# A change to a kernel

A Trainium2 kernel in raw Bass. Each change is traced through the code before it is run; then its result is given, and at the end why.

## The inputs

From the reference program:

~~~python
kernel_name = 'mk_metaformer_d1_conv_nchw1024_r4_504821'
~~~

The reference program's inputs, by name, type and shape:

~~~text
x: float32 [8, 256, 16, 16]
L0_conv_w1: float32 [8, 8]
L0_conv_b1: float32 [8]
L0_conv_gn_gamma: float32 [8]
L0_conv_gn_beta: float32 [8]
L0_conv_w_dw: float32 [8, 1, 3, 3]
L0_conv_b_dw: float32 [8]
L0_conv_w_pw: float32 [8, 8]
L0_conv_b_pw: float32 [8]
L0_conv_w_fp: float32 [8, 8]
L0_conv_b_fp: float32 [8]
L0_ffn_Wg: float32 [256, 8]
L0_ffn_W1: float32 [8, 256, 1024]
L0_ffn_b1: float32 [8, 1024]
L0_ffn_W2: float32 [8, 1024, 256]
L0_ffn_b2: float32 [8, 256]
~~~

## The kernel

This version passes the check below. Parts that the changes do not touch are left out, as marked.

~~~python
from contextlib import ExitStack
import numpy as np
import concourse.bass as bass
from concourse import mybir
ALU = mybir.AluOpType
ACT = mybir.ActivationFunctionType
AX_X = mybir.AxisListType.X
F32 = mybir.dt.float32
F16 = mybir.dt.float16
I32 = mybir.dt.int32
U32 = mybir.dt.uint32
U8 = mybir.dt.uint8
P = 128
B, C, H, W = 8, 256, 16, 16
PX = H * W
NTOK = B * PX
NBLK = NTOK // P
CG = 8
HALVES = C // P
NT = B * HALVES
PAD = H + 2
KW = W // 2 + 1
NF = H * KW
NMIX = 2 * NF + H + W
TAPS = 3
E, F, TOP_K = 8, 1024, 2
DC, FC = C // P, F // P
SLOTS_MOST = NTOK * TOP_K
TILES = SLOTS_MOST // P + E - 1
TCOL = TILES + 1
TROWS = NTOK + P
EPS_C, EPS_G = 1e-6, 1e-5
XS, WS, HS, GS = 64.0, 256.0, 16.0, 16384.0
LOW = -3e38
PIECE = DC * F
EXPERT = 4 * PIECE
EARLY = 4
FIRST = SLOTS_MOST // P // E
QUARTERS = 4
NQ = E * QUARTERS
QF = F * DC // 2
NSTG = 4
QUARTERS_FIRST = QUARTERS
QUARTERS_AHEAD = QUARTERS
UNROLL = 4
LEAD = 3
NBIAS = 4
SCALES_BEHIND = 5
MULTIPLES = 1.5 * P * 2 ** 23
DVE_GATES = 12
POOL_PADS = 6
TINY = 1e-30
def _columns(widths):
    at, out = 0, {}
    for name, n in widths:
        out[name] = slice(at, at + n)
        at += n
    return out, at
CONST, NCONST = _columns([("ident", P), ("blocks", P), ("resize", H), ("own", CG),
                          ("tiles", TCOL), ("before", E * E), ("steps", NBLK), ("token", NBLK), ("rev", E),
                          ("spare", 1), ("minusrow", 1), ("spread", P), ("dft", DC * NMIX)])
C16, NC16 = _columns([("ident", P), ("earlier", P), ("ones", P), ("bias", P), ("iota", P), ("tiles", TCOL)])
PAR, NPAR = _columns([("w1", CG), ("wpw", CG), ("wdw", 9), ("b1", 1), ("gamma", 1), ("beta", 1),
                      ("bdw", 1), ("bpw", 1), ("bfp", 1), ("betarow", CG), ("wfp", CG * CG),
                      ("bpwrow", P), ("wg", HALVES * E), ("b1e", E * FC)])
def build(nc, x_tok, const, const16, params, w1, w2, b2, out):
    with ExitStack() as ctx:
        def sb(name, shape, dt=F32):
            return ctx.enter_context(nc.sbuf_tensor(name, shape, dt))
        def sem(name):
            return ctx.enter_context(nc.semaphore(name))
        xn_rows = nc.dram_tensor("xn_rows", [TROWS, C], F32, kind="Internal").ap()
        wbytes = sb("wt", [P, 2 * (E * EXPERT + NSTG * 2 * QF)], U8)
        wt = wbytes[:, :].bitcast(F16)
        late = wt[:, EARLY * EXPERT:].bitcast(F32)
# ... lines 76 to 89 left out
        fb = sb("fb", [P, 6144])
# ... lines 91 to 93 left out
        b2t = sb("b2t", [P, NBIAS, C])
        b1t = sb("b1t", [P, NBIAS, FC])
        perm = sb("perm", [P, E], U32)
        def view(at, n, dt=F32):
            v = fb[:, at:at + n]
            return v if dt is F32 else v.bitcast(dt)
# ... lines 100 to 106 left out
        def place(n, at, size):
            return wt[:, n * EXPERT + at:n * EXPERT + at + size]
# ... lines 109 to 113 left out
        xg = view(0, UNROLL * C).rearrange("p (s n) -> p s n", s=UNROLL)
        xT = view(1024, 512, F16).rearrange("p (s n) -> p s n", s=2)
        hid = view(1536, 2 * F).rearrange("p (s n) -> p s n", s=2)
        hhi = view(3584, F, F16).rearrange("p (s n) -> p s n", s=2)
        hlo = view(4608, F, F16).rearrange("p (s n) -> p s n", s=2)
        yb = view(5632, 2 * C).rearrange("p (s n) -> p s n", s=2)
        bn6 = sb("bn6", [P, NBLK, 6])
# ... lines 121 to 125 left out
        scrap = sb("scrap", [P, 1])
# ... lines 127 to 145 left out
        s2c = sb("s2c", [P, NT])
# ... lines 147 to 156 left out
        sel16 = sb("sel16", [P, NBLK, E], F16)
        cnt = sb("cnt", [P, E])
        tcnt = sb("tcnt", [P, 3, E])
        slot = sb("slot", [P, NBLK, E])
        pick, picked = [late[:, at:at + 2 * NBLK * E].rearrange("p (a k e) -> p a k e", a=2, k=NBLK) for at in (2880, 3136)]
        psum_pick = sb("picked", [P, 2, 2, NBLK])
        shift64 = sb("shift64", [P, NBLK])
        place16 = sb("place16", [P, 4, 2, NBLK], F16)
        tok16 = sb("tok16", [P, NBLK], F16)
        texpf = late[:, 2560:2560 + TCOL * E].rearrange("p (i e) -> p i e", e=E)
        texpc = sb("texpc", [P, TCOL])
        texp = sb("texp", [P, TCOL], I32)
        idx = sb("idx", [P, TCOL], I32)
        gates = sb("gates", [P, TCOL])
        found = sb("found", [P, TCOL])
        ps = ctx.enter_context(nc.psum_tensor("ps", [P, 8, 512], F32))
        QB, WB = [6, 7], [0, 1]
        xT_ps = ps[:, 0, 0:256]
        def h_ps(s):
            return ps[:, 1 + 2 * s:3 + 2 * s, :].rearrange("p b n -> p (b n)")
        def y_ps(s):
            return ps[:, 5 + s, :]
# ... lines 179 to 188 left out
        lo_done = sem("lo_done")
        dve_step = sem("dve_step")
# ... lines 191 to 228 left out
        xThi_done = sem("xThi_done")
# ... lines 230 to 237 left out
        table_done = sem("table_done")
        spare_zero = sem("spare_zero")
        g_in = [sem(f"g_in{i}") for i in range(UNROLL)]
        add_out = sem("add_out")
        xT_mm = sem("xT_mm")
        xT_done = sem("xT_done")
        l1_mm = sem("l1_mm")
        gelu_done = sem("gelu_done")
        hhi_done = sem("hhi_done")
        h_done = sem("h_done")
        ylo_done = sem("ylo_done")
        l2_mm = sem("l2_mm")
        y_done = sem("y_done")
        def quarter(h, part):
            at, q = h // QUARTERS * EXPERT, h % QUARTERS
            if q < DC:
                return wt[:, at + part * PIECE + q * F:at + part * PIECE + (q + 1) * F]
            at += 2 * PIECE + (q - DC) * 2 * QF
            return wt[:, at:at + 2 * QF].rearrange("p (f v d) -> p f v d", v=2, d=C)[:, :, part, :]
        def quarters_at(n):
            if n == 0:
                return range(0)
            return range(QUARTERS if n == 1 else n + QUARTERS_AHEAD, min(n + QUARTERS_AHEAD + 1, NQ))
        def slot_of(u):
            return u if u < 4 else u % 2
        def staged(h):
            piece = stg[:, h % NSTG, :]
            return piece if h % QUARTERS < DC else piece.rearrange("p (f d) -> p f d", d=C)
        w1_dram = w1.rearrange("e (c p) f -> e p c f", p=P)
        w2_dram = w2.rearrange("e (c p) d -> e p c d", p=P)
        out_rows = out[0:NTOK, :].rearrange("(k p) c -> p k c", p=P)
        xn_dram = xn_rows[0:NTOK, :].rearrange("(k p) c -> p k c", p=P)
        x_dram = x_tok.rearrange("(k p) c -> p k c", p=P)
        col = lambda name, k=0: par[:, PAR[name].start + k:PAR[name].start + k + 1]
        cc = lambda name: cst[:, CONST[name]]
# ... lines 273 to 275 left out
        def _(sp):
# ... lines 277 to 286 left out
            def load(h):
                if h % QUARTERS == 0:
                    sp.reg_load(expert, perm[0:1, h // QUARTERS:h // QUARTERS + 1].bitcast(I32))
                e = sp.snap(expert, min_val=0, max_val=E - 1)
                if h >= NSTG:
                    sp.wait_ge(lo_done, h - NSTG + 1)
                q = h % QUARTERS
                if q < DC:
                    src = w1_dram[bass.ds(e, 1), :, q, :].rearrange("e p f -> (e p) f")
                else:
                    n = FC // 2
                    src = w2_dram[bass.ds(e, 1), :, (q - DC) * n:(q - DC + 1) * n, :].rearrange("e p c d -> (e p) c d")
                sp.dma_start(staged(h), src).then_inc(stg_in[h % NSTG], 16)
            tile_place, tile_expert = sp.alloc_register("tile_place"), sp.alloc_register("tile_expert")
            def biases(i):
                sp.reg_load(tile_place, texp[0:1, i:i + 1])
                at = sp.snap(tile_place, min_val=0, max_val=E - 1)
                sp.reg_load(tile_expert, perm[0:1, bass.ds(at, 1)].bitcast(I32))
                e = sp.snap(tile_expert, min_val=0, max_val=E - 1)
                if i >= NBIAS:
                    sp.wait_ge(y_done, i - NBIAS + 1)
                sp.dma_start(b1t[:, i % NBIAS, :], params[:, bass.ds(e * FC + PAR["b1e"].start, FC)])\
                    .then_inc(bias_in[i % NBIAS], 16)
                sp.dma_start(b2t[:, i % NBIAS, :], b2[0:1, bass.ds(e * C, C)].broadcast_to([P, C]))\
                    .then_inc(bias_in[i % NBIAS], 16)
            def rows_out(b):
                sp.wait_ge(xn_done, 2 * b + 2)
                sp.dma_start(xn_dram[:, 2 * b:2 * b + 2, :], xn[:, 2 * b:2 * b + 2, :]).then_inc(xn_out, 16)
            for b in range(B):
                sp.wait_ge(t_done, b + 1)
                sp.dma_start(out_rows[:, 2 * b:2 * b + 2, :], xt[:, 2 * b:2 * b + 2, :]).then_inc(t_out, 16)
                if b == B - 2:
                    for early in range(B - 1):
                        rows_out(early)
            sp.wait_ge(perm_done, 1)
            for h in range(NSTG):
                load(h)
            rows_out(B - 1)
            sp.wait_ge(table_done, 2)
            for i in range(NBIAS):
                biases(i)
            for h in range(NSTG, NSTG + QUARTERS_FIRST):
                load(h)
            for n in range(1, TILES):
                if n + NBIAS - 1 < TILES:
# ... lines 332 to 337 left out
        def _(pool):
# ... lines 339 to 345 left out
            def scales(b):
                at = slice(2 * b, 2 * b + 2)
                pool.wait_ge(var_t, b + 1)
                g.tensor_scalar(shift64[:, at], tmv[:, at, 0], -1.0, None, ALU.mult)
                g.tensor_scalar(trs64[:, at], tmv[:, at, 1], EPS_G, 1.0 / XS ** 2, ALU.add, ALU.mult).then_inc(pool_step, 1)
                pool.wait_ge(pool_step, 2 * b + 1)
                g.tensor_tensor(out=trs64[:, at], in0=trs64[:, at], in1=minus_half[:, at], op=ALU.pow)\
                    .then_inc(pool_step, 1)
                pool.wait_ge(pool_step, 2 * b + 2)
                g.tensor_tensor(out=shift64[:, at], in0=shift64[:, at], in1=trs64[:, at], op=ALU.mult).then_inc(trs_done, 1)
# ... lines 356 to 391 left out
            def gather(i):
                g = i % UNROLL
                if i >= UNROLL:
                    pool.wait_ge(xT_mm, i - (UNROLL - 1))
                nc.gpsimd.indirect_dma_start(
                    out=xg[:, g, :], out_offset=None, in_=xn_rows,
                    in_offset=bass.IndirectOffsetOnAxis(ap=idx[:, i:i + 1].bitcast(U32), axis=0),
                ).then_inc(g_in[g], 16)
            def add(i):
                if i > 0:
                    pool.wait_ge(add_out, 16 * i)
                pool.wait_ge(y_done, i + 1)
                nc.gpsimd.indirect_dma_start(
                    out=out, out_offset=bass.IndirectOffsetOnAxis(ap=idx[:, i:i + 1].bitcast(U32), axis=0),
                    in_=yb[:, i % 2, :], in_offset=None, compute_op=ALU.add).then_inc(add_out, 16)
            for i in range(LEAD):
                gather(i)
            for i in range(TILES + LEAD):
# ... lines 410 to 414 left out
        def _(act):
            def split_hi(h):
                act.wait_ge(stg_in[h % NSTG], 16 * (h // NSTG + 1))
                nc.scalar.activation(quarter(h, 0), staged(h), ACT.Copy, scale=WS).then_inc(hi_done, 1)
            def deviation(dst, var, eps, done):
                nc.scalar.activation(dst, var, ACT.Sqrt, bias=eps[:, 0:1]).then_inc(done, 1)
# ... lines 421 to 443 left out
            def shift(u):
                act.wait_ge(taps_mm, u + 1)
                if u >= 4:
                    act.wait_ge(map_done, u - 3 if u < 6 else u - 1)
                for r in range(TAPS):
                    q = slice(32 * r, 32 * r + 32)
                    src, dst, n = max(r - 1, 0), max(1 - r, 0), H - abs(r - 1)
                    a = nc.scalar.activation(
                        shifted[slot_of(u)][q, :].rearrange("p (t h w) -> p t h w", t=2, w=W)[:, :, dst:dst + n, :],
                        ps[q, QB[u % 2], :].rearrange("p (t h w) -> p t h w", t=2, w=W)[:, :, src:src + n, :],
                        ACT.Copy)
                a.then_inc(shift_done, 1)
# ... lines 456 to 471 left out
            def sigmoids(u):
                act.wait_ge(map_done, u + 1)
                for t in (2 * u, 2 * u + 1):
                    if t == 0:
                        act.wait_ge(coef_done, 5)
                    if t >= 2:
                        act.wait_ge(z_done, t - 1)
                    nc.scalar.activation(sig[:, t % 2, :], ps[:, WB[u % 2], (t % 2) * PX:(t % 2 + 1) * PX],
                                         ACT.Sigmoid, bias=bias[:, t:t + 1]).then_inc(sig_done, 1)
            def rows(b):
                act.wait_ge(trs_done, b + 1)
                for k in (2 * b, 2 * b + 1):
                    nc.scalar.activation(xn[:, k, :], xt[:, k, :], ACT.Identity, bias=shift64[:, k:k + 1],
                                         scale=trs64[:, k:k + 1]).then_inc(xn_done, 1)
            def turned_hi(n):
                act.wait_ge(xT_mm, n + 1)
                if n >= 2:
                    act.wait_ge(l1_mm, n - 1)
                nc.scalar.activation(xT[:, n % 2, 0:C], xT_ps, ACT.Copy).then_inc(xThi_done, 1)
            for u in range(B):
                sigmoids(u)
                if u in (0, 1, 4, 5):
# ... lines 494 to 504 left out
            for n in range(TILES):
# ... lines 506 to 508 left out
                for h in quarters_at(n):
                    if h == 3 * QUARTERS:
                        act.wait_ge(table_mm, 2)
                    split_hi(h)
                act.wait_ge(bias_in[n % NBIAS], 32 * (n // NBIAS + 1))
                act.wait_ge(l1_mm, n + 1)
                if n >= 2:
                    act.wait_ge(h_done, n - 1)
                for f in range(FC):
                    a = nc.scalar.activation(hid[:, s, f * P:(f + 1) * P], h_ps(s)[:, f * P:(f + 1) * P],
                                             ACT.Gelu_apprx_tanh, bias=b1t[:, n % NBIAS, f:f + 1],
                                             scale=1.0 / (XS * WS))
                a.then_inc(gelu_done, 1)
        @block.tensor
        def _(pe):
# ... lines 524 to 531 left out
            def x_logits(b):
                if b == 0:
                    pe.wait_ge(small_ready, 2)
                pe.wait_ge(tr_copied, b + 1)
                for k in range(2):
                    o = (2 * b + k) * E
                    for a in range(HALVES):
                        m = pe.matmul(ps[:, 7, o:o + E], xc[:, b % 2, a * PX + k * P:a * PX + (k + 1) * P],
                                      wgc[:, a, :], start=(b == 0 and k == 0 and a == 0), stop=(a == HALVES - 1),
                                      skip_group_check=True)
                if b == B - 1:
                    m.then_inc(x_logit_mm, 1)
# ... lines 544 to 569 left out
            def taps(u):
                if u >= 2:
                    pe.wait_ge(shift_done, u - 1)
                for k in range(TAPS):
                    m = pe.matmul(ps[0:96, QB[u % 2], :], tapw[:, k, :],
                                  xln_pad[:, 2 * u:2 * u + 2, 1:1 + H, k:k + W],
                                  start=(k == 0), stop=(k == TAPS - 1))
                m.then_inc(taps_mm, 1)
# ... lines 578 to 640 left out
            def table(v, n, bank):
                for k in range(2 * NBLK):
                    if k % NBLK == 0:
                        pe.wait_ge(hot_done, k // NBLK + 1 if v == 1 else 3)
                    m = pe.matmul(ps[:, bank, 0:n * TCOL], hot[:, k, :], pay[:, k, v:v + n, :].rearrange("p v i -> p (v i)"),
                                  start=(k == 0), stop=(k == 2 * NBLK - 1))
                m.then_inc(table_mm, 1)
            table(1, 1, 7)
            for k in range(24):
                pe.matmul(ps[:, 3, :], c16[:, C16["ones"]], c16[:, 0:512], start=True, stop=True)
            pe.wait_ge(table_done, 2)
            def turn(n):
                g = n % UNROLL
                pe.wait_ge(g_in[g], 16 * (n // UNROLL) + 16)
                for c in range(DC):
                    m = pe.transpose(xT_ps[:, c * P:(c + 1) * P], xg[:, g, c * P:(c + 1) * P], ident)
                m.then_inc(xT_mm, 1)
            expert = [pe.alloc_register(f"expert{n}") for n in range(UNROLL)]
            def load_expert(n):
                pe.reg_load(expert[n % UNROLL], texp[0:1, n:n + 1])
            def piece(e, at, n):
                return wbytes[:, bass.ds(e * (2 * EXPERT) + 2 * at, 2 * n)].bitcast(F16)
            def step(n):
                s = n % 2
                one, two = n < TILES, n >= 2
                if n % FIRST == 0 and n < FIRST * E:
                    pe.wait_ge(lo_done, QUARTERS * (n // FIRST) + DC)
                if n % FIRST == 2 and n < FIRST * E:
                    pe.wait_ge(lo_done, QUARTERS * (n // FIRST + 1))
                if one:
                    e1 = pe.snap(expert[n % UNROLL], min_val=0, max_val=E - 1)
                if two:
                    e2 = pe.snap(expert[(n - 2) % UNROLL], min_val=0, max_val=E - 1)
                if n == 2:
                    pe.wait_ge(h_done, 1)
                if one:
                    pe.wait_ge(xT_done, n + 1)
                else:
                    pe.wait_ge(h_done, n - 1)
                for f in range(FC):
                    for c in range(DC if one else 0):
                        pe.lower_ap(piece(e1, c * F + f * P + P - 1, 1))
                        pe.lower_ap(piece(e1, PIECE + c * F + f * P + P - 1, 1))
                    if two:
                        pe.lower_ap(piece(e2, 2 * PIECE + f * 2 * C, 2 * C))
                    for c in range(DC if one else 0):
                        dst = h_ps(s)[:, f * P:(f + 1) * P]
                        hi = piece(e1, c * F + f * P, P)
                        lo = piece(e1, PIECE + c * F + f * P, P)
                        pe.matmul(dst, hi, xT[:, s, c * P:(c + 1) * P], start=(c == 0 and f % 4 == 0), stop=False,
                                  skip_group_check=True)
                        pe.matmul(dst, hi, xT[:, s, (2 + c) * P:(3 + c) * P], start=False, stop=False,
                                  skip_group_check=True)
                        m = pe.matmul(dst, lo, xT[:, s, c * P:(c + 1) * P], start=False, stop=(c == DC - 1),
                                      skip_group_check=True)
                        if (f, c) == (FC - 1, DC - 1):
                            m.then_inc(l1_mm, 1)
                    if two:
                        w = piece(e2, 2 * PIECE + f * 2 * C, 2 * C)
                        hi = piece(e2, 2 * PIECE + f * 2 * C, C)
                        pe.matmul(y_ps(s), hhi[:, s, f * P:(f + 1) * P], w, start=(f == 0), stop=False)
                        m = pe.matmul(y_ps(s)[:, 0:C], hlo[:, s, f * P:(f + 1) * P], hi, start=False,
                                      stop=(f == FC - 1))
                        if f == FC - 1:
                            m.then_inc(l2_mm, 1)
                    if f == 1 and n + 1 < TILES:
                        turn(n + 1)
                    if f == FC // 2 and n + 1 < TILES:
                        load_expert(n + 1)
# ... lines 710 to 716 left out
        def _(dve):
            v = nc.vector
            steps = [0]
            def link(ins):
                steps[0] += 1
                ins.then_inc(dve_step, 1)
                dve.wait_ge(dve_step, steps[0])
            def split_lo(h):
                dve.wait_ge(hi_done, h + 1)
                v.scalar_tensor_tensor(out=quarter(h, 1), in0=staged(h), scalar=WS, in1=quarter(h, 0),
                                       op0=ALU.mult, op1=ALU.subtract).then_inc(lo_done, 1)
            def diag(dst, row):
                return v.tensor_tensor(out=dst.rearrange("p (g c) -> p g c", c=CG),
                                       in0=cc("blocks").rearrange("p (g c) -> p g c", c=CG),
                                       in1=row.unsqueeze(1).broadcast_to([P, P // CG, CG]), op=ALU.mult)
            v.memset(eps_c, EPS_C)
            v.memset(eps_g, EPS_G).then_inc(eps_set, 1)
            v.memset(ones_row[:, :], 1.0)
            v.memset(w1d[:, :], 1.0 / C).then_inc(small_ready, 1)
            def stats_c(b):
                if b % 2 == 0:
                    dve.wait_ge(x_in[b // 2], 16)
                for k in (2 * b, 2 * b + 1):
                    ins = v.bn_stats(bn6[:, k, :], xt[:, k, :])
                link(ins)
                for k in (2 * b, 2 * b + 1):
                    ins = v.bn_aggr(mv[:, k, :], bn6[:, k, :])
                ins.then_inc(var_c, 1)
            def norm_c(b):
                dve.wait_ge(dev_c, b + 1)
                link(v.reciprocal(rstd[:, 2 * b:2 * b + 2], dev[:, 2 * b:2 * b + 2]))
                for k in (2 * b, 2 * b + 1):
                    ins = v.tensor_scalar(xln_tok[:, k, :], xt[:, k, :], mv[:, k, 0:1], rstd[:, k:k + 1],
                                          ALU.subtract, ALU.mult)
                ins.then_inc(ln_done, 1)
            def power(t):
                dve.wait_ge(sq_done, t + 1)
                if t == 0:
                    dve.wait_ge(spare_set, 32)
                v.scalar_tensor_tensor(out=mag[:, t, :], in0=sq[:, t % 2, 0:NF], scalar=TINY, in1=sq[:, t % 2, NF:2 * NF],
                                       op0=ALU.max, op1=ALU.add).then_inc(mag_done, 1)
# ... lines 758 to 830 left out
            def gate(t):
                dve.wait_ge(gate_row, t + 1)
                gv = gated[:, t].rearrange("p (h w) -> p h w", w=W)
                v.tensor_tensor(out=gv, in0=gv, in1=sg[:, t, H:H + W].unsqueeze(1).broadcast_to([P, H, W]),
                                op=ALU.mult).then_inc(gated_done, 1)
# ... lines 836 to 870 left out
            def weigh(t):
                if t >= 4:
                    dve.wait_ge(map_done, t // 2 - 1)
                v.tensor_scalar(coefw[:, t % 4, :], cc("blocks"), coef[:, t:t + 1], None, ALU.mult).then_inc(coef_done, 1)
# ... lines 875 to 882 left out
            def apply_gate(t):
                dve.wait_ge(sig_done, t + 1)
                v.tensor_tensor(out=z[:, t, :].rearrange("p (h w) -> p h w", w=W), in0=inner(t, 1)[:, 0],
                                in1=sig[:, t % 2, :].rearrange("p (h w) -> p h w", w=W), op=ALU.mult).then_inc(z_done, 1)
            def add_x(b):
                dve.wait_ge(zt_done, b + 1)
                v.tensor_tensor(out=xt[:, 2 * b:2 * b + 2, :], in0=ps[:, 2 + b % 2, :].rearrange("p (k c) -> p k c", c=C),
                                in1=xt[:, 2 * b:2 * b + 2, :], op=ALU.add).then_inc(t_done, 1)
            def stats_t(b):
                dve.wait_ge(t_done, b + 1)
                for k in (2 * b, 2 * b + 1):
                    ins = v.bn_stats(bn6[:, k, :], xt[:, k, :])
                link(ins)
                for k in (2 * b, 2 * b + 1):
                    ins = v.bn_aggr(tmv[:, k, :], bn6[:, k, :])
                ins.then_inc(var_t, 1)
# ... lines 899 to 927 left out
            stats_t(B - 1)
            dve.wait_ge(prefix_mm, 1)
            over = view(2176, E * NBLK).rearrange("p (e k) -> p e k", k=NBLK)
            link(v.tensor_tensor(out=over, in0=ps[:, 5, NBLK * E:(NBLK + 1) * E].unsqueeze(2).broadcast_to([P, E, NBLK]),
                                 in1=cc("steps").unsqueeze(1).broadcast_to([P, E, NBLK]), op=ALU.is_gt))
            link(v.tensor_reduce(out=tcnt[:, 0, :], in_=over, axis=AX_X, op=ALU.add))
            link(v.scalar_tensor_tensor(out=key, in0=tcnt[:, 0, :], scalar=float(E), in1=cc("rev"),
                                        op0=ALU.mult, op1=ALU.add))
            ahead = bn6[:, :, :].rearrange("p k a -> p (k a)")[:, 0:E * E].rearrange("p (e j) -> p e j", j=E)
            link(v.tensor_tensor(out=ahead, in0=key.unsqueeze(1).broadcast_to([P, E, E]),
                                 in1=key.unsqueeze(2).broadcast_to([P, E, E]), op=ALU.is_gt))
            low = view(2176 + E * NBLK, E * E).rearrange("p (e j) -> p e j", j=E)
            v.max(out=key_top, in_=key).then_inc(dve_step, 1)
            steps[0] += 1
            link(v.scalar_tensor_tensor(out=low, in0=ahead, scalar=float(P),
                                        in1=tcnt[:, 0, :].unsqueeze(1).broadcast_to([P, E, E]), op0=ALU.mult, op1=ALU.mult))
            v.max_index(out=perm[:, :], in_max=key_top, in_values=key).then_inc(perm_done, 1)
            link(v.tensor_reduce(out=tcnt[:, 1, :], in_=low, axis=AX_X, op=ALU.add))
            link(v.tensor_tensor(out=slot[:, :, :], in0=ps[:, 5, 0:NBLK * E].rearrange("p (k e) -> p k e", e=E),
                                 in1=tcnt[:, 1, :].unsqueeze(1).broadcast_to([P, NBLK, E]), op=ALU.add))
            def choose(dst, src):
                link(v.tensor_tensor(out=picked, in0=pick, in1=src.unsqueeze(1).broadcast_to([P, TOP_K, NBLK, E]),
                                     op=ALU.mult))
                link(v.tensor_reduce(out=dst, in_=picked, axis=AX_X, op=ALU.add))
# ... lines 952 to 968 left out
                dve.wait_ge(pay_done, 1)
                v.tensor_tensor(out=pay[:, half, 1, :], in0=pay[:, half, 0, :], in1=over_tiles(tok16[:, :], NBLK),
                                op=ALU.mult).then_inc(hot_done, 1)
            link(v.scalar_tensor_tensor(out=tcnt[:, 2, :], in0=tcnt[:, 1, :], scalar=1.0 / P, in1=tcnt[:, 0, :],
                                        op0=ALU.mult, op1=ALU.add))
            dve.wait_ge(trs_done, B)
            v.tensor_tensor(out=lg[:, :, :], in0=lg[:, :, :], in1=trs64[:, :].unsqueeze(2).broadcast_to([P, NBLK, E]),
                            op=ALU.mult).then_inc(logit_done, 1)
            dve.wait_ge(table_mm, 1)
            link(v.scalar_tensor_tensor(out=found[:, :], in0=ps[:, 7, 0:TCOL], scalar=0.0,
                                        in1=cc("minusrow").broadcast_to([P, TCOL]), op0=ALU.is_lt, op1=ALU.mult))
            v.scalar_tensor_tensor(out=idx[:, :], in0=ps[:, 7, 0:TCOL], scalar=cc("spare"), in1=found[:, :],
                                   op0=ALU.add, op1=ALU.add).then_inc(table_done, 1)
            link(v.tensor_tensor(out=texpf[:, :, :], in0=cc("tiles").unsqueeze(2).broadcast_to([P, TCOL, E]),
                                 in1=tcnt[:, 2, :].unsqueeze(1).broadcast_to([P, TCOL, E]), op=ALU.is_ge))
            link(v.tensor_reduce(out=texpc[:, :], in_=texpf[:, :, :], axis=AX_X, op=ALU.add))
            v.tensor_scalar(texp[:, :], texpc[:, :], float(E - 1), None, ALU.min).then_inc(table_done, 1)
            def rows_T(n):
                dve.wait_ge(xThi_done, n + 1)
                at = xT[:, n % 2, :]
                v.tensor_tensor(out=at[:, C:2 * C], in0=xT_ps, in1=at[:, 0:C], op=ALU.subtract).then_inc(xT_done, 1)
            def gate_pay():
                for n in (2, 3):
                    ins = v.tensor_tensor(out=pay[:, :, n, :], in0=pay[:, :, 0, :],
                                          in1=over_tiles(flat(place16[:, n]), 2 * NBLK), op=ALU.mult)
                ins.then_inc(hot_done, 1)
# ... lines 995 to 1001 left out
            link(v.tensor_scalar(place16[:, 2], psum_pick[:, 1], GS, None, ALU.mult))
            link(v.scalar_tensor_tensor(out=place16[:, 3], in0=psum_pick[:, 1], scalar=GS, in1=place16[:, 2],
                                        op0=ALU.mult, op1=ALU.subtract))
            rows_T(2)
            def halves(n):
                s = n % 2
                dve.wait_ge(gelu_done, n + 1)
                if n >= 2:
                    dve.wait_ge(l2_mm, n - 1)
                v.tensor_scalar(hhi[:, s, :], hid[:, s, :], HS, None, ALU.mult).then_inc(hhi_done, 1)
                dve.wait_ge(hhi_done, n + 1)
                v.scalar_tensor_tensor(out=hlo[:, s, :], in0=hid[:, s, :], scalar=HS, in1=hhi[:, s, :],
                                       op0=ALU.mult, op1=ALU.subtract).then_inc(h_done, 1)
            def scaled(n):
                s = n % 2
                dve.wait_ge(l2_mm, n + 1)
                dve.wait_ge(bias_in[n % NBIAS], 32 * (n // NBIAS + 1))
                if n >= 2:
                    dve.wait_ge(add_out, 16 * n - 16)
                v.scalar_tensor_tensor(out=yb[:, s, :], in0=b2t[:, n % NBIAS, :], scalar=WS * HS, in1=y_ps(s)[:, C:2 * C],
                                       op0=ALU.mult, op1=ALU.add).then_inc(ylo_done, 1)
                dve.wait_ge(ylo_done, n + 1)
                v.tensor_tensor_reduce(out=yb[:, s, :], in0=y_ps(s)[:, 0:C], in1=yb[:, s, :], scale=gates[:, n:n + 1],
                                       scalar=0.0, op0=ALU.add, op1=ALU.add, accum_out=s2c[:, 0:1]).then_inc(y_done, 1)
            for n in range(1, TILES + 2):
                if n <= TILES:
                    halves(n - 1)
# ... lines 1029 to 1042 left out
def _constants():
# ... lines 1044 to 1048 left out
    lo = np.floor(pos).astype(int)
# ... lines 1050 to 1053 left out
    c[:, CONST["own"]] = p[:, None] % CG == np.arange(CG)
    c[:, CONST["tiles"]] = np.arange(TCOL)
    c[:, CONST["before"]] = (np.arange(E)[None, :] < np.arange(E)[:, None]).ravel()
    c[:, CONST["steps"]] = P * np.arange(NBLK)
    c[:, CONST["token"]] = P * np.arange(NBLK)[None, :] + p[:, None] - NTOK
    c[:, CONST["rev"]] = E - np.arange(E)
    c[:, CONST["minusrow"]] = -p[:, None]
# ... lines 1061 to 1077 left out
    h[:, C16["tiles"]] = np.arange(TCOL)
    return c, h
def kernel(**inputs):
# ... lines 1081 to 1087 left out
    par[:, PAR["w1"]] = np.tile(g["w1"].T, (n, 1))
    par[:, PAR["wpw"]] = np.tile(g["w_pw"].T, (n, 1))
    par[:, PAR["wdw"]] = np.tile(g["w_dw"].reshape(CG, 9), (n, 1))
    for name, key in (("b1", "b1"), ("gamma", "gn_gamma"), ("beta", "gn_beta"), ("bdw", "b_dw"), ("bpw", "b_pw"), ("bfp", "b_fp")):
        par[:, PAR[name]] = np.tile(g[key][:, None], (n, 1))
    par[:, PAR["betarow"]] = g["gn_beta"][None, :]
    par[:, PAR["wfp"]] = g["w_fp"].reshape(1, -1)
    par[:, PAR["bpwrow"]] = np.tile(g["b_pw"], n)[None, :]
# ... lines 1096 to 1106 left out
    aps = [nc.dram_tensor(k, v.shape, mybir.dt.from_np(v.dtype), kind="ExternalInput").ap() for k, v in arrays.items()]
    out = nc.dram_tensor("out", (TROWS, C), F32, kind="ExternalOutput").ap()
# ... lines 1109 to 1113 left out
~~~

## The check

Each version is built for the chip and then run in the instruction-level simulator with its race detector on. The run must end, and the outputs must be finite and agree with the reference within bounds. A version can fail by a data race, a semaphore race, a deadlock, NaN or inf, wrong values, a read of memory that it has not written, or a refusal by the build. The simulator fills memory that was never written with NaN and refuses most reads of bytes that still belong to an earlier tile.

## Change 1, to the kernel above

~~~diff
--- before.py
+++ after.py
@@ -35,13 +35,15 @@
 PIECE = DC * F
 EXPERT = 4 * PIECE
 EARLY = 4
-FIRST = SLOTS_MOST // P // E
+FULL = SLOTS_MOST // P - (E - 1)
+FIRST = [-(-FULL * p // E) for p in range(E)]
+MADE_FIRST = -(-SLOTS_MOST // P // E)
+ROWS = [P] * (SLOTS_MOST // P) + [P * (E - m) // E for m in range(1, E)]
 QUARTERS = 4
 NQ = E * QUARTERS
 QF = F * DC // 2
 NSTG = 4
 QUARTERS_FIRST = QUARTERS
-QUARTERS_AHEAD = QUARTERS
 UNROLL = 4
 LEAD = 3
 NBIAS = 4
@@ -157,6 +159,7 @@
         sel16 = sb("sel16", [P, NBLK, E], F16)
         cnt = sb("cnt", [P, E])
         tcnt = sb("tcnt", [P, 3, E])
+        part = sb("part", [P, 8, E])
         slot = sb("slot", [P, NBLK, E])
         pick, picked = [late[:, at:at + 2 * NBLK * E].rearrange("p (a k e) -> p a k e", a=2, k=NBLK) for at in (2880, 3136)]
         psum_pick = sb("picked", [P, 2, 2, NBLK])
@@ -164,6 +167,7 @@
         place16 = sb("place16", [P, 4, 2, NBLK], F16)
         tok16 = sb("tok16", [P, NBLK], F16)
         texpf = late[:, 2560:2560 + TCOL * E].rearrange("p (i e) -> p i e", e=E)
+        texpl = late[:, 3400:3400 + TCOL * E].rearrange("p (i e) -> p i e", e=E)
         texpc = sb("texpc", [P, TCOL])
         texp = sb("texp", [P, TCOL], I32)
         idx = sb("idx", [P, TCOL], I32)
@@ -255,14 +259,15 @@
             at += 2 * PIECE + (q - DC) * 2 * QF
             return wt[:, at:at + 2 * QF].rearrange("p (f v d) -> p f v d", v=2, d=C)[:, :, part, :]
         def quarters_at(n):
-            if n == 0:
-                return range(0)
-            return range(QUARTERS if n == 1 else n + QUARTERS_AHEAD, min(n + QUARTERS_AHEAD + 1, NQ))
+            upto = lambda n: min(QUARTERS_FIRST + 4 * n // 3, NQ)
+            return range(upto(n - 1), upto(n)) if n > 0 else range(0)
         def slot_of(u):
             return u if u < 4 else u % 2
         def staged(h):
             piece = stg[:, h % NSTG, :]
             return piece if h % QUARTERS < DC else piece.rearrange("p (f d) -> p f d", d=C)
+        def cut(t, n):
+            return t.rearrange("p (f r) -> p f r", r=P)[:, :, 0:ROWS[n]]
         w1_dram = w1.rearrange("e (c p) f -> e p c f", p=P)
         w2_dram = w2.rearrange("e (c p) d -> e p c d", p=P)
         out_rows = out[0:NTOK, :].rearrange("(k p) c -> p k c", p=P)
@@ -299,9 +304,14 @@
                 sp.dma_start(staged(h), src).then_inc(stg_in[h % NSTG], 16)
             tile_place, tile_expert = sp.alloc_register("tile_place"), sp.alloc_register("tile_expert")
             def biases(i):
-                sp.reg_load(tile_place, texp[0:1, i:i + 1])
-                at = sp.snap(tile_place, min_val=0, max_val=E - 1)
-                sp.reg_load(tile_expert, perm[0:1, bass.ds(at, 1)].bitcast(I32))
+                if i < MADE_FIRST:
+                    sp.reg_load(tile_expert, perm[0:1, 0:1].bitcast(I32))
+                else:
+                    if i == MADE_FIRST:
+                        sp.wait_ge(table_done, 2)
+                    sp.reg_load(tile_place, texp[0:1, i:i + 1])
+                    at = sp.snap(tile_place, min_val=0, max_val=E - 1)
+                    sp.reg_load(tile_expert, perm[0:1, bass.ds(at, 1)].bitcast(I32))
                 e = sp.snap(tile_expert, min_val=0, max_val=E - 1)
                 if i >= NBIAS:
                     sp.wait_ge(y_done, i - NBIAS + 1)
@@ -322,9 +332,9 @@
             for h in range(NSTG):
                 load(h)
             rows_out(B - 1)
-            sp.wait_ge(table_done, 2)
             for i in range(NBIAS):
                 biases(i)
+            sp.wait_ge(xT_mm, 2)
             for h in range(NSTG, NSTG + QUARTERS_FIRST):
                 load(h)
             for n in range(1, TILES):
@@ -394,16 +404,16 @@
                 if i >= UNROLL:
                     pool.wait_ge(xT_mm, i - (UNROLL - 1))
                 nc.gpsimd.indirect_dma_start(
-                    out=xg[:, g, :], out_offset=None, in_=xn_rows,
-                    in_offset=bass.IndirectOffsetOnAxis(ap=idx[:, i:i + 1].bitcast(U32), axis=0),
+                    out=xg[0:ROWS[i], g, :], out_offset=None, in_=xn_rows,
+                    in_offset=bass.IndirectOffsetOnAxis(ap=idx[0:ROWS[i], i:i + 1].bitcast(U32), axis=0),
                 ).then_inc(g_in[g], 16)
             def add(i):
                 if i > 0:
                     pool.wait_ge(add_out, 16 * i)
                 pool.wait_ge(y_done, i + 1)
                 nc.gpsimd.indirect_dma_start(
-                    out=out, out_offset=bass.IndirectOffsetOnAxis(ap=idx[:, i:i + 1].bitcast(U32), axis=0),
-                    in_=yb[:, i % 2, :], in_offset=None, compute_op=ALU.add).then_inc(add_out, 16)
+                    out=out, out_offset=bass.IndirectOffsetOnAxis(ap=idx[0:ROWS[i], i:i + 1].bitcast(U32), axis=0),
+                    in_=yb[0:ROWS[i], i % 2, :], in_offset=None, compute_op=ALU.add).then_inc(add_out, 16)
             for i in range(LEAD):
                 gather(i)
             for i in range(TILES + LEAD):
@@ -487,7 +497,7 @@
                 act.wait_ge(xT_mm, n + 1)
                 if n >= 2:
                     act.wait_ge(l1_mm, n - 1)
-                nc.scalar.activation(xT[:, n % 2, 0:C], xT_ps, ACT.Copy).then_inc(xThi_done, 1)
+                nc.scalar.activation(cut(xT[:, n % 2, 0:C], n), cut(xT_ps, n), ACT.Copy).then_inc(xThi_done, 1)
             for u in range(B):
                 sigmoids(u)
                 if u in (0, 1, 4, 5):
@@ -515,7 +525,7 @@
                 if n >= 2:
                     act.wait_ge(h_done, n - 1)
                 for f in range(FC):
-                    a = nc.scalar.activation(hid[:, s, f * P:(f + 1) * P], h_ps(s)[:, f * P:(f + 1) * P],
+                    a = nc.scalar.activation(hid[:, s, f * P:f * P + ROWS[n]], h_ps(s)[:, f * P:f * P + ROWS[n]],
                                              ACT.Gelu_apprx_tanh, bias=b1t[:, n % NBIAS, f:f + 1],
                                              scale=1.0 / (XS * WS))
                 a.then_inc(gelu_done, 1)
@@ -648,25 +658,28 @@
             table(1, 1, 7)
             for k in range(24):
                 pe.matmul(ps[:, 3, :], c16[:, C16["ones"]], c16[:, 0:512], start=True, stop=True)
-            pe.wait_ge(table_done, 2)
             def turn(n):
                 g = n % UNROLL
                 pe.wait_ge(g_in[g], 16 * (n // UNROLL) + 16)
                 for c in range(DC):
-                    m = pe.transpose(xT_ps[:, c * P:(c + 1) * P], xg[:, g, c * P:(c + 1) * P], ident)
+                    m = pe.transpose(xT_ps[:, c * P:c * P + ROWS[n]], xg[0:ROWS[n], g, c * P:(c + 1) * P],
+                                     ident[0:ROWS[n], 0:ROWS[n]])
                 m.then_inc(xT_mm, 1)
             expert = [pe.alloc_register(f"expert{n}") for n in range(UNROLL)]
             def load_expert(n):
+                if n == MADE_FIRST:
+                    pe.wait_ge(table_done, 2)
                 pe.reg_load(expert[n % UNROLL], texp[0:1, n:n + 1])
             def piece(e, at, n):
                 return wbytes[:, bass.ds(e * (2 * EXPERT) + 2 * at, 2 * n)].bitcast(F16)
             def step(n):
                 s = n % 2
                 one, two = n < TILES, n >= 2
-                if n % FIRST == 0 and n < FIRST * E:
-                    pe.wait_ge(lo_done, QUARTERS * (n // FIRST) + DC)
-                if n % FIRST == 2 and n < FIRST * E:
-                    pe.wait_ge(lo_done, QUARTERS * (n // FIRST + 1))
+                rows, rows2 = ROWS[min(n, TILES - 1)], ROWS[max(n - 2, 0)]
+                if n - 2 in FIRST:
+                    pe.wait_ge(lo_done, QUARTERS * (FIRST.index(n - 2) + 1))
+                if n in FIRST:
+                    pe.wait_ge(lo_done, QUARTERS * FIRST.index(n) + DC)
                 if one:
                     e1 = pe.snap(expert[n % UNROLL], min_val=0, max_val=E - 1)
                 if two:
@@ -684,22 +697,22 @@
                     if two:
                         pe.lower_ap(piece(e2, 2 * PIECE + f * 2 * C, 2 * C))
                     for c in range(DC if one else 0):
-                        dst = h_ps(s)[:, f * P:(f + 1) * P]
+                        dst = h_ps(s)[:, f * P:f * P + rows]
                         hi = piece(e1, c * F + f * P, P)
                         lo = piece(e1, PIECE + c * F + f * P, P)
-                        pe.matmul(dst, hi, xT[:, s, c * P:(c + 1) * P], start=(c == 0 and f % 4 == 0), stop=False,
+                        pe.matmul(dst, hi, xT[:, s, c * P:c * P + rows], start=(c == 0 and f % 4 == 0), stop=False,
                                   skip_group_check=True)
-                        pe.matmul(dst, hi, xT[:, s, (2 + c) * P:(3 + c) * P], start=False, stop=False,
+                        pe.matmul(dst, hi, xT[:, s, (2 + c) * P:(2 + c) * P + rows], start=False, stop=False,
                                   skip_group_check=True)
-                        m = pe.matmul(dst, lo, xT[:, s, c * P:(c + 1) * P], start=False, stop=(c == DC - 1),
+                        m = pe.matmul(dst, lo, xT[:, s, c * P:c * P + rows], start=False, stop=(c == DC - 1),
                                       skip_group_check=True)
                         if (f, c) == (FC - 1, DC - 1):
                             m.then_inc(l1_mm, 1)
                     if two:
                         w = piece(e2, 2 * PIECE + f * 2 * C, 2 * C)
                         hi = piece(e2, 2 * PIECE + f * 2 * C, C)
-                        pe.matmul(y_ps(s), hhi[:, s, f * P:(f + 1) * P], w, start=(f == 0), stop=False)
-                        m = pe.matmul(y_ps(s)[:, 0:C], hlo[:, s, f * P:(f + 1) * P], hi, start=False,
+                        pe.matmul(y_ps(s)[0:rows2, :], hhi[:, s, f * P:f * P + rows2], w, start=(f == 0), stop=False)
+                        m = pe.matmul(y_ps(s)[0:rows2, 0:C], hlo[:, s, f * P:f * P + rows2], hi, start=False,
                                       stop=(f == FC - 1))
                         if f == FC - 1:
                             m.then_inc(l2_mm, 1)
@@ -732,6 +745,7 @@
             v.memset(eps_c, EPS_C)
             v.memset(eps_g, EPS_G).then_inc(eps_set, 1)
             v.memset(ones_row[:, :], 1.0)
+            v.memset(texp[:, 0:MADE_FIRST], 0)
             v.memset(w1d[:, :], 1.0 / C).then_inc(small_ready, 1)
             def stats_c(b):
                 if b % 2 == 0:
@@ -928,23 +942,40 @@
             stats_t(B - 1)
             dve.wait_ge(prefix_mm, 1)
             over = view(2176, E * NBLK).rearrange("p (e k) -> p e k", k=NBLK)
-            link(v.tensor_tensor(out=over, in0=ps[:, 5, NBLK * E:(NBLK + 1) * E].unsqueeze(2).broadcast_to([P, E, NBLK]),
+            ahead = bn6[:, :, :].rearrange("p k a -> p (k a)")[:, 0:E * E].rearrange("p (e j) -> p e j", j=E)
+            low, ahead_last = [view(2176 + E * NBLK + i * E * E, E * E).rearrange("p (e j) -> p e j", j=E)
+                               for i in range(2)]
+            full, start, end = tcnt[:, 0, :], tcnt[:, 1, :], tcnt[:, 2, :]
+            last, key_last, full_slots, nth_last, behind, moved, at_last, nth = [part[:, i, :] for i in range(8)]
+            counts = ps[:, 5, NBLK * E:(NBLK + 1) * E]
+            before = ps[:, 5, 0:NBLK * E].rearrange("p (k e) -> p k e", e=E)
+            by_j = lambda x: x.unsqueeze(1).broadcast_to([P, E, E])
+            by_e = lambda x: x.unsqueeze(2).broadcast_to([P, E, E])
+            by_k = lambda x: x.unsqueeze(1).broadcast_to([P, NBLK, E])
+            link(v.tensor_tensor(out=over, in0=counts.unsqueeze(2).broadcast_to([P, E, NBLK]),
                                  in1=cc("steps").unsqueeze(1).broadcast_to([P, E, NBLK]), op=ALU.is_gt))
-            link(v.tensor_reduce(out=tcnt[:, 0, :], in_=over, axis=AX_X, op=ALU.add))
-            link(v.scalar_tensor_tensor(out=key, in0=tcnt[:, 0, :], scalar=float(E), in1=cc("rev"),
+            link(v.tensor_reduce(out=full, in_=over, axis=AX_X, op=ALU.add))
+            v.scalar_tensor_tensor(out=key, in0=full, scalar=float(E), in1=cc("rev"), op0=ALU.mult, op1=ALU.add)
+            v.scalar_tensor_tensor(out=last, in0=full, scalar=-float(P), in1=counts, op0=ALU.mult, op1=ALU.add)
+            v.tensor_reduce(out=scrap[:, :], in_=full, axis=AX_X, op=ALU.add)
+            link(v.tensor_scalar(full_slots, full, float(P), None, ALU.mult))
+            v.tensor_tensor(out=ahead, in0=by_j(key), in1=by_e(key), op=ALU.is_gt)
+            v.max(out=key_top, in_=key)
+            link(v.scalar_tensor_tensor(out=key_last, in0=last, scalar=float(E), in1=cc("rev"),
                                         op0=ALU.mult, op1=ALU.add))
-            ahead = bn6[:, :, :].rearrange("p k a -> p (k a)")[:, 0:E * E].rearrange("p (e j) -> p e j", j=E)
-            link(v.tensor_tensor(out=ahead, in0=key.unsqueeze(1).broadcast_to([P, E, E]),
-                                 in1=key.unsqueeze(2).broadcast_to([P, E, E]), op=ALU.is_gt))
-            low = view(2176 + E * NBLK, E * E).rearrange("p (e j) -> p e j", j=E)
-            v.max(out=key_top, in_=key).then_inc(dve_step, 1)
-            steps[0] += 1
-            link(v.scalar_tensor_tensor(out=low, in0=ahead, scalar=float(P),
-                                        in1=tcnt[:, 0, :].unsqueeze(1).broadcast_to([P, E, E]), op0=ALU.mult, op1=ALU.mult))
             v.max_index(out=perm[:, :], in_max=key_top, in_values=key).then_inc(perm_done, 1)
-            link(v.tensor_reduce(out=tcnt[:, 1, :], in_=low, axis=AX_X, op=ALU.add))
-            link(v.tensor_tensor(out=slot[:, :, :], in0=ps[:, 5, 0:NBLK * E].rearrange("p (k e) -> p k e", e=E),
-                                 in1=tcnt[:, 1, :].unsqueeze(1).broadcast_to([P, NBLK, E]), op=ALU.add))
+            v.scalar_tensor_tensor(out=low, in0=ahead, scalar=float(P), in1=by_j(full), op0=ALU.mult, op1=ALU.mult)
+            link(v.tensor_tensor(out=ahead_last, in0=by_j(key_last), in1=by_e(key_last), op=ALU.is_gt))
+            v.tensor_reduce(out=start, in_=low, axis=AX_X, op=ALU.add)
+            v.tensor_reduce(out=nth_last, in_=ahead_last, axis=AX_X, op=ALU.add)
+            far = view(2176 + E * NBLK + 2 * E * E, NBLK * E).rearrange("p (k e) -> p k e", e=E)
+            link(v.tensor_tensor(out=far, in0=before, in1=by_k(full_slots), op=ALU.is_ge))
+            link(v.scalar_tensor_tensor(out=behind, in0=nth_last, scalar=scrap[:, 0:1], in1=full,
+                                        op0=ALU.add, op1=ALU.subtract))
+            v.tensor_tensor(out=slot[:, :, :], in0=before, in1=by_k(start), op=ALU.add)
+            link(v.scalar_tensor_tensor(out=moved, in0=behind, scalar=float(P), in1=start, op0=ALU.mult, op1=ALU.subtract))
+            link(v.tensor_tensor(out=far, in0=far, in1=by_k(moved), op=ALU.mult))
+            link(v.tensor_tensor(out=slot[:, :, :], in0=slot[:, :, :], in1=far, op=ALU.add))
             def choose(dst, src):
                 link(v.tensor_tensor(out=picked, in0=pick, in1=src.unsqueeze(1).broadcast_to([P, TOP_K, NBLK, E]),
                                      op=ALU.mult))
@@ -969,8 +1000,6 @@
                 dve.wait_ge(pay_done, 1)
                 v.tensor_tensor(out=pay[:, half, 1, :], in0=pay[:, half, 0, :], in1=over_tiles(tok16[:, :], NBLK),
                                 op=ALU.mult).then_inc(hot_done, 1)
-            link(v.scalar_tensor_tensor(out=tcnt[:, 2, :], in0=tcnt[:, 1, :], scalar=1.0 / P, in1=tcnt[:, 0, :],
-                                        op0=ALU.mult, op1=ALU.add))
             dve.wait_ge(trs_done, B)
             v.tensor_tensor(out=lg[:, :, :], in0=lg[:, :, :], in1=trs64[:, :].unsqueeze(2).broadcast_to([P, NBLK, E]),
                             op=ALU.mult).then_inc(logit_done, 1)
@@ -979,14 +1008,24 @@
                                         in1=cc("minusrow").broadcast_to([P, TCOL]), op0=ALU.is_lt, op1=ALU.mult))
             v.scalar_tensor_tensor(out=idx[:, :], in0=ps[:, 7, 0:TCOL], scalar=cc("spare"), in1=found[:, :],
                                    op0=ALU.add, op1=ALU.add).then_inc(table_done, 1)
-            link(v.tensor_tensor(out=texpf[:, :, :], in0=cc("tiles").unsqueeze(2).broadcast_to([P, TCOL, E]),
-                                 in1=tcnt[:, 2, :].unsqueeze(1).broadcast_to([P, TCOL, E]), op=ALU.is_ge))
-            link(v.tensor_reduce(out=texpc[:, :], in_=texpf[:, :, :], axis=AX_X, op=ALU.add))
-            v.tensor_scalar(texp[:, :], texpc[:, :], float(E - 1), None, ALU.min).then_inc(table_done, 1)
+            def places():
+                tiles = cc("tiles").unsqueeze(2).broadcast_to([P, TCOL, E])
+                by_tile = lambda x: x.unsqueeze(1).broadcast_to([P, TCOL, E])
+                v.scalar_tensor_tensor(out=end, in0=start, scalar=1.0 / P, in1=full, op0=ALU.mult, op1=ALU.add)
+                v.tensor_tensor(out=at_last, in0=behind, in1=full, op=ALU.add)
+                link(v.tensor_reduce(out=nth, in_=ahead, axis=AX_X, op=ALU.add))
+                v.tensor_scalar(nth, nth, -float(E), None, ALU.add)
+                v.tensor_tensor(out=texpf[:, :, :], in0=tiles, in1=by_tile(end), op=ALU.is_ge)
+                link(v.tensor_tensor(out=texpl, in0=tiles, in1=by_tile(at_last), op=ALU.is_equal))
+                link(v.tensor_tensor(out=texpl, in0=texpl, in1=by_tile(nth), op=ALU.mult))
+                link(v.tensor_tensor(out=texpf[:, :, :], in0=texpf[:, :, :], in1=texpl, op=ALU.add))
+                link(v.tensor_reduce(out=texpc[:, :], in_=texpf[:, :, :], axis=AX_X, op=ALU.add))
+                v.tensor_scalar(texp[:, MADE_FIRST:TCOL], texpc[:, MADE_FIRST:TCOL], float(E - 1), None, ALU.min)\
+                    .then_inc(table_done, 1)
             def rows_T(n):
                 dve.wait_ge(xThi_done, n + 1)
                 at = xT[:, n % 2, :]
-                v.tensor_tensor(out=at[:, C:2 * C], in0=xT_ps, in1=at[:, 0:C], op=ALU.subtract).then_inc(xT_done, 1)
+                v.tensor_tensor(out=cut(at[:, C:2 * C], n), in0=cut(xT_ps, n), in1=cut(at[:, 0:C], n), op=ALU.subtract).then_inc(xT_done, 1)
             def gate_pay():
                 for n in (2, 3):
                     ins = v.tensor_tensor(out=pay[:, :, n, :], in0=pay[:, :, 0, :],
@@ -1002,27 +1041,30 @@
             link(v.tensor_scalar(place16[:, 2], psum_pick[:, 1], GS, None, ALU.mult))
             link(v.scalar_tensor_tensor(out=place16[:, 3], in0=psum_pick[:, 1], scalar=GS, in1=place16[:, 2],
                                         op0=ALU.mult, op1=ALU.subtract))
+            places()
             rows_T(2)
             def halves(n):
                 s = n % 2
                 dve.wait_ge(gelu_done, n + 1)
                 if n >= 2:
                     dve.wait_ge(l2_mm, n - 1)
-                v.tensor_scalar(hhi[:, s, :], hid[:, s, :], HS, None, ALU.mult).then_inc(hhi_done, 1)
+                full_h, hi, lo = cut(hid[:, s, :], n), cut(hhi[:, s, :], n), cut(hlo[:, s, :], n)
+                v.tensor_scalar(hi, full_h, HS, None, ALU.mult).then_inc(hhi_done, 1)
                 dve.wait_ge(hhi_done, n + 1)
-                v.scalar_tensor_tensor(out=hlo[:, s, :], in0=hid[:, s, :], scalar=HS, in1=hhi[:, s, :],
-                                       op0=ALU.mult, op1=ALU.subtract).then_inc(h_done, 1)
+                v.scalar_tensor_tensor(out=lo, in0=full_h, scalar=HS, in1=hi, op0=ALU.mult, op1=ALU.subtract)\
+                    .then_inc(h_done, 1)
             def scaled(n):
                 s = n % 2
                 dve.wait_ge(l2_mm, n + 1)
                 dve.wait_ge(bias_in[n % NBIAS], 32 * (n // NBIAS + 1))
                 if n >= 2:
                     dve.wait_ge(add_out, 16 * n - 16)
-                v.scalar_tensor_tensor(out=yb[:, s, :], in0=b2t[:, n % NBIAS, :], scalar=WS * HS, in1=y_ps(s)[:, C:2 * C],
+                q = slice(0, ROWS[n])
+                v.scalar_tensor_tensor(out=yb[q, s, :], in0=b2t[q, n % NBIAS, :], scalar=WS * HS, in1=y_ps(s)[q, C:2 * C],
                                        op0=ALU.mult, op1=ALU.add).then_inc(ylo_done, 1)
                 dve.wait_ge(ylo_done, n + 1)
-                v.tensor_tensor_reduce(out=yb[:, s, :], in0=y_ps(s)[:, 0:C], in1=yb[:, s, :], scale=gates[:, n:n + 1],
-                                       scalar=0.0, op0=ALU.add, op1=ALU.add, accum_out=s2c[:, 0:1]).then_inc(y_done, 1)
+                v.tensor_tensor_reduce(out=yb[q, s, :], in0=y_ps(s)[q, 0:C], in1=yb[q, s, :], scale=gates[q, n:n + 1],
+                                       scalar=0.0, op0=ALU.add, op1=ALU.add, accum_out=s2c[q, 0:1]).then_inc(y_done, 1)
             for n in range(1, TILES + 2):
                 if n <= TILES:
                     halves(n - 1)
@@ -1054,7 +1096,7 @@
     c[:, CONST["own"]] = p[:, None] % CG == np.arange(CG)
     c[:, CONST["tiles"]] = np.arange(TCOL)
     c[:, CONST["before"]] = (np.arange(E)[None, :] < np.arange(E)[:, None]).ravel()
-    c[:, CONST["steps"]] = P * np.arange(NBLK)
+    c[:, CONST["steps"]] = P * np.arange(1, NBLK + 1) - 0.5
     c[:, CONST["token"]] = P * np.arange(NBLK)[None, :] + p[:, None] - NTOK
     c[:, CONST["rev"]] = E - np.arange(E)
     c[:, CONST["minusrow"]] = -p[:, None]
~~~

### Trace

1. Hunks in diff order.
- Constants: `FULL`, list `FIRST`, `MADE_FIRST`, `ROWS`; `QUARTERS_AHEAD` goes.
- New SBUF `part` [P,8,E], 256 bytes per partition; view `texpl` at `late` 3400.
- New `quarters_at`; helper `cut`.
- SP: `biases` reads `perm[0]` for `i < MADE_FIRST`, `table_done` wait moved, new `xT_mm` wait.
- Pool: gather and add cover `ROWS[i]` partitions.
- ACT: `turned_hi` and Gelu cut to `ROWS[n]` columns.
- PE: `table_done` wait moved into `load_expert`, `lo_done` waits re-keyed, operands cut.
- DVE: memset of `texp[:, 0:4]`, new slot arithmetic, `places()` moved later, `halves`, `rows_T`, `scaled` cut.
- `steps` constant becomes 128(k+1) - 0.5.

2. Numbers. NTOK = 2048, slots 4096, 32 dense tiles, TILES = 39, TCOL = 40. FULL = 25. `FIRST` = [0,4,7,10,13,16,19,22]; MADE_FIRST = 4. `ROWS` is 32 entries of 128, then 112, 96, 80, 64, 48, 32, 16: 39 entries, equal to TILES.

3. Layout. `over` counts k with count > 128(k+1) - 0.5, so `full` is floor(count/128), at most 16. Eight remainders of at most 127 leave at least 3080 slots in full tiles, hence at least 25 full tiles. The top p experts hold at least ceil(25p/8) of them, so place p cannot start before `FIRST[p]`, and tiles 0 to 3 always belong to place 0. This agrees with `texp` = 0 there and with `perm[0:1, 0:1]` in `biases`.

4. Are the shorter last tiles long enough? Let full tiles be 32 - r; remainders sum to 128r. The k-th largest (from 1) is at most 128r/k and sits at tile 31 - r + k. For k > r its row count is 128(8-k+r)/8. The requirement is 8r <= k(8-k+r); the right side is concave in k and equals 8r at k = r and at k = 8, so it holds between. Example r = 3, k = 8: 48 against 48. With r = 0, all remainders are empty. Rows fit exactly.

5. Slot arithmetic. `behind` = nth_last + total - full. For rank at or above 128·full, `moved` = 128·behind - start gives slot = 128(nth_last + total) + remainder rank. Otherwise slot = before + start. Both keys end in `rev`, so ties are distinct. In `places()` a tail tile has 8 ends passed, plus `nth` - 8, which yields the expert's place. Unmatched tiles clamp to 7. Values are right.

6. Same-engine hazards on DVE. The Trainium skill warns that DRAIN does not protect a read after write on VectorE, so each consumer needs a wait.
- `key`, `last`, `scrap` precede the link on `full_slots`; readers follow.
- `ahead`, `key_top` precede the link on `key_last`; `max_index` and `low` follow.
- `low` precedes the link on `ahead_last`; `start` follows.
- `start`, `nth_last` precede the link on `far`; `behind` and `slot` follow.
- First `slot` precedes the link on `moved`; the last add follows the link on `far`.
- In `places()`: `end`, `at_last` before the link on `nth`; the scaled `nth` and `texpf` before the link on `texpl`; then every step but the last, the write of `texp`, is linked.
Each has a completion wait between, with VectorE strictly FIFO.

7. Operands. `last`, `over`, `far`, `slot` take one PSUM tensor (bank 5) and one SBUF tensor, within the rule of one PSUM tensor input per VectorE instruction. `scrap[:, 0:1]` is a legal pointer scalar. Does some other engine write `scrap` at that time? Its other uses are among the omitted lines; no printed writer exists. This stays open as a risk, as do the tenants of `fb` 2432 to 2560 (`far`) and of `late` 3400 to 3720 (`texpl`). In the printed views, `picked` ends at 3392, and `hid` reaches 2432 only after the table has produced gathers.

8. Later overwriting of `texpl`. Expert place 4 begins at `late` 0; h = 18 covers 2048 to 3072 and h = 19 covers 3072 to 4096. `upto(11)` = 18, `upto(12)` = 20, so ACT writes these at n = 12, after `l1_mm` for tile 11, which follows `xT_done` 12, which follows `places()` on DVE. Ordered.

9. `texp` readers. `load_expert(0..3)` reads bytes written by the early memset, whose successor on DVE signals `small_ready`; PE waits `small_ready` 2 in `x_logits(0)`. `places()` writes columns 4 onward only. PE's `load_expert(4)`, in `step(3)`, and SP's `biases(4)` each wait `table_done` 2.

10. What did PE's removed wait protect? Bank 7 is read by `idx`. The next turn waits `g_in`, whose gather needs `idx`. A second table waits `hot_done` 3, given by `gate_pay` after `idx` in DVE order. Bank 7 is covered.

11. Deadlock around `places()`. It precedes `rows_T(2)`, and `step(3)` needs tile 3 transposed, hence later. If Pool's omitted wait asked for `table_done` 2, early `rows_T` calls could block; the `idx` instruction has its own increment, which makes 1 sufficient, but that wait is not printed. SP's `xT_mm` 2 comes no later than `step(0)` at f = 1, which needs `lo_done` 2 from loads 0 and 1, already issued.

12. Weight pacing. `step(n)` at `FIRST[p]` needs 4p + 2 quarters. Against `upto(n-2)`: n = 4 needs 6, has 6; n = 13 needs 18, has 18; n = 22 needs 30, has 30. Second-layer waits: n = 2 needs 4, made before the loop; n = 6 needs 8, `upto(4)` = 9; n = 24 needs 32, `upto(22)` = 32. So splits never depend on the step waiting for them. The SP loop body is partly omitted, but initial loads 0 to 7 still fit `quarters_at(1)` starting at 4.

13. Cut operands, last tile n = 38, 16 rows. Gather writes `xg[0:16]`; the transpose reads 16 partitions with `ident[0:16, 0:16]` and fills 16 columns per half. `cut` gives [128,2,16] in `xT` and [128,8,16] in `hhi`, `hlo`. Layer one streams 16 columns; `start` at f % 4 == 0 clears the whole bank, so later groups overwrite. Layer two at n = 40 uses `rows2` = 16 and writes `y_ps[0:16]`; `scaled(38)` and the add read 16 rows. No uncut read remains.

14. Weighing. No printed line fails. The riskiest new access is `behind` reading `scrap`, closed on DVE by the links after `full_slots`, open only for unseen writers; next come `far` and `texpl` over unseen tenants. The forecast is a pass, with a data race as the main alternative.

Verdict before the run: it passes the check (chance of passing: 77 in 100).

### Result

The version passed the check.

## Why change 1 passed

A near version failed with a data race:

~~~text
RaceCondition: Single-core race (core 0)
WRITE(fb) without proper synchronization with prior op READ(fb) which is DVE instruction #313, but this WRITE is only synchronized with DVE instructions through #304.
Prior Instruction I-9674 : DVE TensorReduce out=[dt.float32@part_set+56:[[64, 128], [1, 8]]] in=[dt.float32@fb_set+2304:[[6144, 128], [8, 8], [1, 8]]] op=AluOpType.add axis=AxisListType.X  update:S[dve_step]++1
Current Instruction I-1984 : ACT Activation out=[dt.float32@fb_set+2304:[[6144, 128], [1, 128]]] in=[dt.float32@ps_set+1280:[[4096, 128], [1, 128]], dt.float32@b1t_set+6:[[32, 128], [1, 1]], 0.00006103515625, 0] func=ActivationFunctionType.Gelu_apprx_tanh 
~~~

From that version to this one:

~~~diff
--- before.py
+++ after.py
@@ -943,6 +943,7 @@
             dve.wait_ge(prefix_mm, 1)
             over = view(2176, E * NBLK).rearrange("p (e k) -> p e k", k=NBLK)
-            ahead, low, ahead_last = [view(2176 + E * NBLK + i * E * E, E * E).rearrange("p (e j) -> p e j", j=E)
-                                      for i in range(3)]
+            ahead = bn6[:, :, :].rearrange("p k a -> p (k a)")[:, 0:E * E].rearrange("p (e j) -> p e j", j=E)
+            low, ahead_last = [view(2176 + E * NBLK + i * E * E, E * E).rearrange("p (e j) -> p e j", j=E)
+                               for i in range(2)]
             full, start, end = tcnt[:, 0, :], tcnt[:, 1, :], tcnt[:, 2, :]
             last, key_last, full_slots, nth_last, behind, moved, at_last, nth = [part[:, i, :] for i in range(8)]
@@ -968,5 +969,5 @@
             v.tensor_reduce(out=start, in_=low, axis=AX_X, op=ALU.add)
             v.tensor_reduce(out=nth_last, in_=ahead_last, axis=AX_X, op=ALU.add)
-            far = view(2176 + E * NBLK + 3 * E * E, NBLK * E).rearrange("p (k e) -> p k e", e=E)
+            far = view(2176 + E * NBLK + 2 * E * E, NBLK * E).rearrange("p (k e) -> p k e", e=E)
             link(v.tensor_tensor(out=far, in0=before, in1=by_k(full_slots), op=ALU.is_ge))
             link(v.scalar_tensor_tensor(out=behind, in0=nth_last, scalar=scrap[:, 0:1], in1=full,
~~~

The delicate place is `ahead`. It is written in the slot arithmetic, but `places()` reads it again much later, in `link(v.tensor_reduce(out=nth, in_=ahead, axis=AX_X, op=ALU.add))`. By then ACT may already be applying Gelu to tile 0.

In the near version `ahead` was the first of three views of `fb`, at 2176 + 128 = 2304. `hid` half 0 covers `fb` 1536 to 2560, so Gelu's write for f = 6 starts at 1536 + 768 = 2304. The message names this pair: a DVE `TensorReduce` into `part_set+56` (row 7, `nth`) reading `fb_set+2304`, and an ACT write to `fb_set+2304`. ACT was ordered only after DVE #304, while the read is #313. That Gelu waits for layer one of tile 0, not for `places()`, which stands just before `rows_T(2)`.

Here `ahead = bn6[:, :, :]...[:, 0:E * E]` takes 64 of the 96 floats in `bn6`, outside `fb`; the last printed writer of `bn6` before it is `stats_t(B - 1)`. `low` and `ahead_last` stay in `fb`, but their reductions finish in the slot arithmetic. The rule comes from code and message: a scratch view read late must not share bytes with a buffer whose writer does not wait for that read.

On a chip. No chip run of this version is shown, and a pass in the simulator leaves that open.

The trace in hindsight. The forecast was right. The counts in steps 2 to 5, 8 and 12 recompute.

The trace is incomplete at the point that matters: step 6 orders `ahead` within DVE but never asks where its bytes lie or who may overwrite them before `nth`, and step 14 ranks `scrap`, `far` and `texpl` as the risks instead. Step 7 held the useful fact, that `hid` overlaps scratch in `fb`, but applied it only to `far`.

Steps 7, 9, 11 and 12 rested partly on left-out lines: other users of `scrap`, the second `small_ready` increment, Pool's table wait, the SP loop and the early splits. The pass settles these for the simulator.

To carry over. When a change adds a late read of an old scratch view, or moves such a view, check which buffer shares its bytes and whether that buffer's first writer on another engine waits for the late read.
